# A change to a kernel

A Trainium2 kernel in raw Bass. Each change is traced through the code before it is run; then its result is given, and at the end why.

## The inputs

From the reference program:

~~~python
kernel_name = 'mk_adj_preln_d1_adj_r2_b00a43'
_drawn_inputs = setup_inputs
def setup_inputs(seed: int=0):
    np.random.seed(seed)
    _w = jnp.asarray
    def _rec_inputs():
        import jax
        import jax.numpy as jnp
        _gk = jax.random.key(seed)
        x = 0.0001732 + 1 * jax.random.normal(jax.random.fold_in(_gk, 1), (5120, 64), jnp.float32)
        _a = jax.random.bernoulli(jax.random.fold_in(_gk, 2), 0.00078125, (5120, 5120))
        _af = _a.astype(jnp.float32)
        _af = _af * jax.random.uniform(jax.random.fold_in(_gk, 3), (5120, 5120), jnp.float32, 0.05, 0.02)
        adj = _af
        return (x, adj)
    x, adj = _rec_inputs()
    def _L0_gnn_setup():
        import jax, jax.numpy as jnp
        import numpy as np
        N_USERS = 2048
        N_ITEMS = 3072
        EMB = 64
        LN_EPS = 1e-05
        key = jax.random.key(seed)
        ks = jax.random.split(key, 10)
        N = N_USERS + N_ITEMS
        ego = jax.random.normal(ks[0], (N, EMB), jnp.float32)
        adj = (jax.random.uniform(ks[1], (N, N), jnp.float32) < 0.01).astype(jnp.float32) * 0.02
        xav = float(np.sqrt(6.0 / (EMB + EMB)))
        W_u = jax.random.uniform(ks[2], (EMB, EMB), jnp.float32, -xav, xav)
        W_i = jax.random.uniform(ks[3], (EMB, EMB), jnp.float32, -xav, xav)
        diag_u = jax.random.uniform(ks[4], (N_USERS,), jnp.float32, 0.99, 1.01)
        diag_i = jax.random.uniform(ks[5], (N_ITEMS,), jnp.float32, 0.99, 1.01)
        par_u = jax.random.uniform(ks[6], (2,), jnp.float32, 0.0, 0.99)
        par_i = jax.random.uniform(ks[7], (2,), jnp.float32, 0.0, 0.99)
        ln_gamma = jnp.ones((EMB,), jnp.float32)
        ln_beta = jnp.zeros((EMB,), jnp.float32)
        return {'ego_embeddings': ego, 'adj': adj, 'W_u': W_u, 'diag_u': diag_u, 'par_u': par_u, 'W_i': W_i, 'diag_i': diag_i, 'par_i': par_i, 'ln_gamma': ln_gamma, 'ln_beta': ln_beta}
    _L0_gnn_all = _L0_gnn_setup()
    _L0_gnn_in = {k: v for k, v in _L0_gnn_all.items() if k in ('W_u', 'diag_u', 'par_u', 'W_i', 'diag_i', 'par_i', 'ln_gamma', 'ln_beta')}
    del _L0_gnn_all
    return {'x': x, 'adj': adj, 'L0_gnn_W_u': _L0_gnn_in['W_u'], 'L0_gnn_diag_u': _L0_gnn_in['diag_u'], 'L0_gnn_par_u': _L0_gnn_in['par_u'], 'L0_gnn_W_i': _L0_gnn_in['W_i'], 'L0_gnn_diag_i': _L0_gnn_in['diag_i'], 'L0_gnn_par_i': _L0_gnn_in['par_i'], 'L0_gnn_ln_gamma': _L0_gnn_in['ln_gamma'], 'L0_gnn_ln_beta': _L0_gnn_in['ln_beta']}
def setup_inputs(seed=0):
    import zlib
    import numpy as np
    out = dict(_drawn_inputs(seed))
    spreads = {'L0_gnn_ln_gamma': (1.0, 0.2), 'L0_gnn_ln_beta': (0.0, 0.1)}
    factors = {'L0_gnn_diag_u': 8.0, 'L0_gnn_W_i': 2.767, 'L0_gnn_diag_i': 8.0}
    for name, (base, spread) in spreads.items():
        noise = np.random.default_rng([zlib.crc32(name.encode()), seed]).standard_normal(out[name].shape)
        drawn = base * np.exp(spread * noise) if base else spread * noise
        out[name] = jnp.asarray(drawn.astype(out[name].dtype))
    for name, factor in factors.items():
        out[name] = (out[name] * factor).astype(out[name].dtype)
    return out
~~~

## The kernel

This version passes the check below.

~~~python
import concourse.bass as bass
from concourse import mybir
from contextlib import ExitStack
def gnn_layer_kernel(nc, x, adj, W_u, diag_u, par_u, W_i, diag_i, par_i, gamma, beta, out):
    fp32 = mybir.dt.float32
    ALU = mybir.AluOpType
    ACT = mybir.ActivationFunctionType
    AX = mybir.AxisListType
    P = 128
    Q = 32
    NQ = P // Q
    N, D = x.shape
    BANK = 512
    ROWS = BANK
    GROUPS = N // ROWS
    PAIRS = GROUPS // 2
    RB = ROWS // P
    WIDTH = 2 * BANK
    PANELS = N // WIDTH
    BLOCKS = WIDTH // P
    SEG = WIDTH // NQ
    RETAINED = 4
    RPAIRS = RETAINED // 2
    SPAIRS = PAIRS - RPAIRS
    RING = 6
    HELD_BACK = RETAINED - 1
    HELD_TILES = BLOCKS // 2
    EARLY = 4
    FIRST_LAG = 4
    USER_GROUPS = diag_u.shape[0] // ROWS
    USER_PAIRS = USER_GROUPS // 2
    USER_BLOCKS = USER_GROUPS * RB
    ALL_BLOCKS = GROUPS * RB
    UB = 2 * RB
    EPS = 1e-5
    ctx = ExitStack()
    with ctx:
        def sb(name, shape, dt=fp32):
            return ctx.enter_context(nc.sbuf_tensor(name, shape, dt))
        def pb(name, shape, dt=fp32):
            return ctx.enter_context(nc.psum_tensor(name, shape, dt))
        def sem(name):
            return ctx.enter_context(nc.semaphore(name))
        panel = sb("panel", [P, GROUPS, RB * WIDTH])
        x_sb = sb("x_sb", [P, ALL_BLOCKS, D])
        e_sb = sb("e_sb", [P, ALL_BLOCKS, D])
        at_ring = sb("at_ring", [P, RING, 2, ROWS])
        tT_sb = sb("tT_sb", [D, WIDTH])
        t_blocks = sb("t_blocks", [P, BLOCKS, D])
        t_strided = sb("t_strided", [P, BLOCKS, D])
        ident = sb("ident", [P, P])
        w_blk = sb("w_blk", [P, 2, P])
        c_blk = sb("c_blk", [P, P])
        cg_blk = sb("cg_blk", [P, P])
        diag_sb = sb("diag_sb", [P, ALL_BLOCKS])
        par_sb = sb("par_sb", [P, 2, 2])
        par_product = sb("par_product", [P, 2, 1])
        gamma_sb = sb("gamma_sb", [P, D])
        beta_sb = sb("beta_sb", [P, D])
        eps_sb = sb("eps_sb", [P, 1])
        root_warm = sb("root_warm", [P, 1])
        stats = sb("stats", [P, 2 * PAIRS, 5, UB])
        h_ps = [pb(f"h_ps{k}", [P, BANK]) for k in range(PAIRS)]
        tT_ps = pb("tT_ps", [P, BANK])
        tr_ps = [pb(f"tr_ps{k}", [P, BANK]) for k in range(2)]
        x_in = [sem(f"x_in{u}") for u in range(PAIRS)]
        diag_in = sem("diag_in")
        affine_in = sem("affine_in")
        w_in = sem("w_in")
        w_zeroed = sem("w_zeroed")
        eps_ready = sem("eps_ready")
        ident_ready = sem("ident_ready")
        c_ready = sem("c_ready")
        centred = sem("centred")
        squared = sem("squared")
        summed = sem("summed")
        rooted = sem("rooted")
        normed = sem("normed")
        root_warmed = sem("root_warmed")
        ego_ready = sem("ego_ready")
        ego_turned = sem("ego_turned")
        egoT_ready = sem("egoT_ready")
        y_ready = sem("y_ready")
        res_summed = sem("res_summed")
        res_ready = sem("res_ready")
        e_ready = sem("e_ready")
        h_zeroed = sem("h_zeroed")
        natural_in = [sem(f"natural_in{g}") for g in range(GROUPS)]
        second_in = [sem(f"second_in{g}") for g in range(GROUPS)]
        t_summed = sem("t_summed")
        tr_filled = sem("tr_filled")
        tr_emptied = sem("tr_emptied")
        tT_ready = sem("tT_ready")
        t_turned = sem("t_turned")
        t_ready = sem("t_ready")
        at_filled = sem("at_filled")
        at_used = sem("at_used")
        h_summed = sem("h_summed")
        hT_ready = sem("hT_ready")
        h_turned = sem("h_turned")
        out_ready = sem("out_ready")
        last_out_ready = sem("last_out_ready")
        out_normed = sem("out_normed")
        out_scaled = sem("out_scaled")
        stored = sem("stored")
        vstep = sem("vstep")
        pstep = sem("pstep")
        def slot_natural(g):
            return panel[:, g, :].rearrange("p (r c) -> p r c", r=RB)
        def slot_columns(g, b):
            return slot_natural(g)[:, :, b * P:(b + 1) * P]
        def slots_second(k, b, halves):
            pair = panel[:, 2 * k + halves.start:2 * k + halves.stop, :].rearrange("p g (m c b) -> p (g m) c b", c=Q, b=BLOCKS)
            return pair[:, :, :, b]
        def work(g, k):
            return panel[:, g, k * BANK:(k + 1) * BANK]
        def rows64(ap):
            return ap.rearrange("p (n d) -> p n d", d=D)
        def by_group(bank):
            return bank[:, :].rearrange("p (r h d) -> p h r d", h=2, d=D)
        def per_row(ap):
            return ap.rearrange("p (n o) -> p n o", o=1).to_broadcast([P, UB, D])
        def per_column(ap):
            return ap.rearrange("p (o d) -> p o d", o=1).to_broadcast([P, UB, D])
        def unit(t, u):
            return t[:, u * UB:(u + 1) * UB, :]
        def load_natural(eng, g, p):
            src = adj[g * ROWS:(g + 1) * ROWS, bass.ds(p * WIDTH, WIDTH)]
            eng.dma_start(slot_natural(g), src.rearrange("(p r) c -> p r c", p=P)).then_inc(natural_in[g], 16)
        def load_second(eng, g, p, quadrants):
            for q in quadrants:
                src = adj[g * ROWS:(g + 1) * ROWS, bass.ds(p * WIDTH + q * SEG, SEG)]
                dst = panel[q * Q:(q + 1) * Q, g, :].rearrange("p (m c) -> p m c", c=SEG)
                eng.dma_start(dst, src.rearrange("(m p) c -> p m c", p=Q)).then_inc(second_in[g], 16)
        EGO_SLOT = GROUPS - 1
        OUT_SLOT = 0
        block = ctx.enter_context(nc.Block())
        @block.sync
        def _(sp):
            def load_x(u):
                src = x[u * 2 * ROWS:(u + 1) * 2 * ROWS, :].rearrange("(g p r) d -> p g (r d)", p=P, r=RB)
                dst = unit(x_sb, u).rearrange("p (g r) d -> p g (r d)", r=RB)
                sp.dma_start(dst, src).then_inc(x_in[u], 16)
            load_x(0)
            load_natural(sp, 0, 0)
            sp.wait_ge(w_zeroed, 1)
            for s, W in enumerate((W_u, W_i)):
                for half in range(2):
                    sp.dma_start(w_blk[half * D:(half + 1) * D, s, half * D:(half + 1) * D], W[:, :]).then_inc(w_in, 16)
            for u in range(1, PAIRS):
                load_x(u)
            for g in range(1, GROUPS):
                if g == EGO_SLOT:
                    sp.wait_ge(e_ready, PAIRS)
                load_natural(sp, g, 0)
            def second_half_of_queue(p):
                for g in range(RETAINED, GROUPS):
                    sp.wait_ge(t_summed, p * GROUPS + (g + 1))
                    load_second(sp, g, p, range(0, NQ // 2))
            with sp.Fori(0, PANELS - 1) as p:
                second_half_of_queue(p)
                for g in range(GROUPS):
                    if g < RETAINED:
                        sp.wait_ge(h_summed, p * RPAIRS + (g // 2 + 1))
                    else:
                        sp.wait_ge(at_filled, p * (SPAIRS * BLOCKS) + (g // 2 - RPAIRS + 1) * BLOCKS)
                    load_natural(sp, g, p + 1)
            second_half_of_queue(PANELS - 1)
            for k in range(PAIRS):
                if k < PAIRS - 1:
                    sp.wait_ge(out_ready, k + 1)
                for half in range(2):
                    if k == PAIRS - 1:
                        sp.wait_ge(last_out_ready, half + 1)
                    g = 2 * k + half
                    dst = out[g * ROWS:(g + 1) * ROWS, :].rearrange("(p r) d -> p (r d)", p=P)
                    src = x_sb[:, g * RB:(g + 1) * RB, :].rearrange("p r d -> p (r d)")
                    sp.dma_start(dst, src).then_inc(stored, 16)
            sp.wait_ge(stored, 16 * 2 * PAIRS)
        @block.gpsimd
        def _(pool):
            pool.memset(w_blk[:, :, :], 0.0).then_inc(w_zeroed, 1)
            pool.memset(ident[:, :], 0.0).then_inc(pstep, 1)
            pool.wait_ge(pstep, 1)
            pool.affine_select(out=ident[:, :], in_=ident[:, :], compare_op=ALU.not_equal, fill=1.0,
                               base=0, pattern=[[-1, P]], channel_multiplier=1).then_inc(ident_ready, 1)
            for u in range(PAIRS):
                pool.wait_ge(ego_ready, u + 1)
                pool.tensor_tensor(unit(x_sb, u), unit(x_sb, u), unit(e_sb, u), ALU.add).then_inc(res_summed, 1)
            pool.wait_ge(affine_in, 16 * 2)
            for u in range(PAIRS):
                pool.wait_ge(res_summed, u + 1)
                pool.tensor_tensor(unit(x_sb, u), unit(x_sb, u), per_column(beta_sb[:, :]),
                                   ALU.add).then_inc(res_ready, 1)
            pool.memset(c_blk[:, :], 0.0).then_inc(pstep, 1)
            pool.wait_ge(pstep, 2)
            for half in range(2):
                pool.memset(c_blk[half * D:(half + 1) * D, half * D:(half + 1) * D], -1.0 / D).then_inc(pstep, 1)
            pool.wait_ge(pstep, 4)
            pool.wait_ge(ident_ready, 1)
            pool.tensor_tensor(c_blk[:, :], c_blk[:, :], ident[:, :], ALU.add).then_inc(pstep, 1)
            pool.wait_ge(pstep, 5)
            pool.tensor_tensor(cg_blk[:, :].rearrange("p (h d) -> p h d", h=2),
                               c_blk[:, :].rearrange("p (h d) -> p h d", h=2),
                               gamma_sb[:, :].rearrange("p (o d) -> p o d", o=1).to_broadcast([P, 2, D]),
                               ALU.mult).then_inc(c_ready, 1)
            for k in range(PAIRS - 1):
                c = rows64(work(OUT_SLOT, k % 2))
                pool.wait_ge(out_normed, 2 * k + 2)
                pool.tensor_tensor(c, c, per_column(gamma_sb[:, :]), ALU.mult).then_inc(out_scaled, 1)
                pool.wait_ge(out_scaled, k + 1)
                pool.tensor_tensor(unit(x_sb, k), unit(x_sb, k), c, ALU.add).then_inc(out_ready, 1)
        @block.scalar
        def _(act):
            for n, par in enumerate((par_u, par_i)):
                act.dma_start(par_sb[:, n, :], par.rearrange("(o n) -> o n", o=1).to_broadcast([P, 2])).then_inc(diag_in, 16)
            for blocks, diag in ((slice(0, USER_BLOCKS), diag_u), (slice(USER_BLOCKS, ALL_BLOCKS), diag_i)):
                act.dma_start(diag_sb[:, blocks].rearrange("p (g r) -> p g r", r=RB),
                              diag.rearrange("(g p r) -> p g r", p=P, r=RB)).then_inc(diag_in, 16)
            act.wait_ge(eps_ready, 1)
            nc.scalar.activation(root_warm[:, :], eps_sb[:, :], ACT.Sqrt).then_inc(root_warmed, 1)
            def squares(n):
                act.wait_ge(centred, n + 1)
                slot = EGO_SLOT if n < PAIRS else OUT_SLOT
                nc.scalar.activation(work(slot, 2 + n % 2), work(slot, n % 2), ACT.Square).then_inc(squared, 1)
            def root(n):
                act.wait_ge(summed, n + 1)
                nc.scalar.activation(stats[:, n, 3, :], stats[:, n, 2, :], ACT.Sqrt,
                                     bias=eps_sb[:, 0:1], scale=1.0 / D).then_inc(rooted, 1)
            def egoT_copy(u):
                act.wait_ge(ego_turned, u + 1)
                if u >= 2:
                    act.wait_ge(y_ready, u - 1)
                nc.scalar.activation(work(EGO_SLOT, 4 + u % 2), h_ps[u][:, :], ACT.Copy).then_inc(egoT_ready, 1)
            for u in range(PAIRS):
                squares(u)
                if u >= 2:
                    egoT_copy(u - 1)
                root(u)
                act.wait_ge(normed, u + 1)
                nc.scalar.activation(unit(e_sb, u), rows64(work(EGO_SLOT, u % 2)), ACT.Relu).then_inc(ego_ready, 1)
                if u == 0:
                    egoT_copy(0)
            egoT_copy(PAIRS - 1)
            for t, v in ((gamma_sb, gamma), (beta_sb, beta)):
                act.dma_start(t[:, :], v.rearrange("(o n) -> o n", o=1).to_broadcast([P, D])).then_inc(affine_in, 16)
            def slot_back(p, g, blocks=range(BLOCKS)):
                for b in blocks:
                    n = g * BLOCKS + b
                    act.wait_ge(tr_filled, p * (RETAINED * BLOCKS) + (n + 1))
                    src = tr_ps[n % 2][:, :].rearrange("c (r s p) -> c s p r", r=RB, s=RB)
                    dst = slot_columns(g, b).rearrange("c s (p r) -> c s p r", r=RB)
                    nc.scalar.activation(dst, src, ACT.Copy).then_inc(tr_emptied, 1)
            def load_second_half(p, g):
                act.wait_ge(t_summed, p * GROUPS + (g + 1))
                load_second(act, g, p, range(NQ // 2, NQ))
            with act.Fori(0, PANELS) as p:
                for g in range(HELD_BACK):
                    slot_back(p, g)
                slot_back(p, HELD_BACK, range(HELD_TILES))
                for g in range(RETAINED, GROUPS - 1):
                    load_second_half(p, g)
                act.wait_ge(t_summed, p * GROUPS + GROUPS)
                nc.scalar.activation(tT_sb[:, BANK:WIDTH], tT_ps[D:P, :], ACT.Copy).then_inc(tT_ready, 1)
                slot_back(p, HELD_BACK, range(HELD_TILES, BLOCKS))
                load_second_half(p, GROUPS - 1)
            def squares_h(k):
                n = PAIRS + k
                act.wait_ge(h_turned, k + 1)
                for half in range(2):
                    for r in range(RB):
                        j = half * RB + r
                        last = nc.scalar.activation(work(OUT_SLOT, 2)[:, j * D:(j + 1) * D],
                                                    by_group(tr_ps[k % 2])[:, half, r, :], ACT.Square,
                                                    accum_out=stats[:, n, 2, j:j + 1])
                last.then_inc(squared, 1)
                act.wait_ge(squared, n + 1)
                nc.scalar.activation(stats[:, n, 3, :], stats[:, n, 2, :], ACT.Sqrt,
                                     bias=eps_sb[:, 0:1], scale=1.0 / D).then_inc(rooted, 1)
            def hT_copy(k):
                if k < RPAIRS:
                    act.wait_ge(h_summed, (PANELS - 1) * RPAIRS + k + 1)
                else:
                    act.wait_ge(at_used, (PANELS - 1) * (SPAIRS * BLOCKS) + (k - RPAIRS + 1) * BLOCKS)
                if k >= 2:
                    act.wait_ge(h_turned, k - 1)
                nc.scalar.activation(work(OUT_SLOT, 4 + k % 2), h_ps[k][:, :], ACT.Copy).then_inc(hT_ready, 1)
            for k in range(PAIRS + 1):
                if k < PAIRS:
                    hT_copy(k)
                if 1 <= k < PAIRS:
                    squares_h(k - 1)
            n = 2 * PAIRS - 1
            act.wait_ge(h_turned, PAIRS)
            nc.scalar.activation(work(OUT_SLOT, 3).rearrange("p (h r d) -> p h r d", h=2, d=D),
                                 by_group(tr_ps[(PAIRS - 1) % 2]), ACT.Square).then_inc(squared, 1)
            act.wait_ge(summed, PAIRS + 1)
            nc.scalar.activation(stats[:, n, 3, :], stats[:, n, 2, :], ACT.Sqrt,
                                 bias=eps_sb[:, 0:1], scale=1.0 / D).then_inc(rooted, 1)
        @block.vector
        def _(dve):
            chain = [0]
            def link(ins):
                chain[0] += 1
                ins.then_inc(vstep, 1)
                dve.wait_ge(vstep, chain[0])
            nc.vector.memset(eps_sb[:, :], EPS).then_inc(eps_ready, 1)
            def centre(n, src, dst):
                link(nc.vector.reduce_sum(stats[:, n, 0, :], src, axis=AX.X))
                link(nc.vector.tensor_scalar(stats[:, n, 1, :], stats[:, n, 0, :], -1.0 / D, None, ALU.mult))
                nc.vector.tensor_tensor(dst, src, per_row(stats[:, n, 1, :]), ALU.add).then_inc(centred, 1)
            def square_sum(n, slot):
                dve.wait_ge(squared, n + 1)
                nc.vector.reduce_sum(stats[:, n, 2, :], rows64(work(slot, 2 + n % 2)), axis=AX.X).then_inc(summed, 1)
            def norm(n, slot):
                dve.wait_ge(rooted, n + 1)
                link(nc.vector.reciprocal(stats[:, n, 4, :], stats[:, n, 3, :]))
                c = rows64(work(slot, n % 2))
                return nc.vector.tensor_tensor(c, c, per_row(stats[:, n, 4, :]), ALU.mult)
            def e_rows(u):
                dve.wait_ge(y_ready, u + 1)
                y = rows64(h_ps[u][:, :])
                scaled = rows64(work(EGO_SLOT, 6))
                if u:
                    dve.wait_ge(e_ready, u)
                link(nc.vector.tensor_tensor(scaled, y, per_row(diag_sb[:, u * UB:(u + 1) * UB]), ALU.mult))
                dve.wait_ge(res_summed, u + 1)
                nc.vector.tensor_tensor(unit(e_sb, u), unit(e_sb, u), scaled, ALU.add).then_inc(e_ready, 1)
                nc.vector.memset(h_ps[u][:, :], 0.0).then_inc(h_zeroed, 1)
            for u in range(PAIRS + 1):
                if u < PAIRS:
                    dve.wait_ge(x_in[u], 16)
                    if u >= 2:
                        dve.wait_ge(ego_ready, u - 1)
                    centre(u, unit(x_sb, u), rows64(work(EGO_SLOT, u % 2)))
                    square_sum(u, EGO_SLOT)
                    norm(u, EGO_SLOT).then_inc(normed, 1)
                if u == 0:
                    dve.wait_ge(diag_in, 16 * 4)
                    link(nc.vector.tensor_tensor(par_product[:, :, :], par_sb[:, :, 0:1], par_sb[:, :, 1:2], ALU.mult))
                    for n, blocks in enumerate((slice(0, USER_BLOCKS), slice(USER_BLOCKS, ALL_BLOCKS))):
                        link(nc.vector.tensor_scalar(diag_sb[:, blocks], diag_sb[:, blocks], par_product[:, n, :],
                                                     None, ALU.mult))
                    e_rows(0)
                if u >= 2:
                    e_rows(u - 1)
            def take_tT(p):
                dve.wait_ge(t_summed, p * GROUPS + GROUPS)
                nc.vector.tensor_copy(tT_sb[:, 0:BANK], tT_ps[0:D, :]).then_inc(tT_ready, 1)
                take_t(p, 0, t_blocks)
            def take_t(p, n, t):
                dve.wait_ge(t_turned, 2 * p + (n + 1))
                nc.vector.tensor_copy(t[:, :, :], rows64(tT_ps[:, :])).then_inc(t_ready, 1)
            def wait_second(p, g):
                dve.wait_ge(second_in[g], p * (16 * NQ) + 16 * NQ)
            def turn_second(p, k, b, halves=slice(0, 2)):
                n = (k - RPAIRS) * BLOCKS + b
                if n >= RING:
                    dve.wait_ge(at_used, p * (SPAIRS * BLOCKS) + (n + 1 - RING))
                turned = nc.vector.transpose(at_ring[:, n % RING, halves, :].rearrange("p g (m c) -> p (g m) c", c=Q),
                                             slots_second(k, b, halves))
                if halves.stop == 2:
                    turned.then_inc(at_filled, 1)
            with dve.Fori(0, PANELS - 1) as p:
                take_tT(p)
                for k in range(RPAIRS, PAIRS):
                    wait_second(p, 2 * k)
                    wait_second(p, 2 * k + 1)
                    for b in range(BLOCKS):
                        if (k, b) == (RPAIRS, EARLY):
                            take_t(p, 1, t_strided)
                        turn_second(p, k, b)
            def scaled_rows(n, bank, half, dst):
                rstd = stats[:, n, 4, half * RB:(half + 1) * RB].rearrange("p (r o) -> p r o", o=1)
                return nc.vector.tensor_tensor(dst.rearrange("p (h r) d -> p h r d", h=2)[:, half, :, :],
                                               by_group(bank)[:, half, :, :], rstd.to_broadcast([P, RB, D]), ALU.mult)
            def norm_h(k):
                n = PAIRS + k
                dve.wait_ge(rooted, n + 1)
                link(nc.vector.reciprocal(stats[:, n, 4, :], stats[:, n, 3, :]))
                if k >= 2:
                    dve.wait_ge(out_ready, k - 1)
                for half in range(2):
                    scaled_rows(n, tr_ps[k % 2], half, rows64(work(OUT_SLOT, k % 2))).then_inc(out_normed, 1)
            last = PANELS - 1
            take_tT(last)
            for k in range(RPAIRS, PAIRS - 1):
                wait_second(last, 2 * k)
                wait_second(last, 2 * k + 1)
                if k == RPAIRS + 1:
                    norm_h(0)
                for b in range(BLOCKS):
                    if (k, b) == (RPAIRS, EARLY):
                        take_t(last, 1, t_strided)
                    turn_second(last, k, b)
            norm_h(1)
            for half in range(2):
                wait_second(last, 2 * k + 2 + half)
                for b in range(RING // 2):
                    turn_second(last, PAIRS - 1, b, slice(half, half + 1))
            for b in range(RING // 2, BLOCKS):
                turn_second(last, PAIRS - 1, b)
            for k in range(2, PAIRS - 1):
                norm_h(k)
            n = 2 * PAIRS - 1
            dve.wait_ge(squared, n + 1)
            nc.vector.reduce_sum(stats[:, n, 2, :], rows64(work(OUT_SLOT, 3)), axis=AX.X).then_inc(summed, 1)
            dve.wait_ge(rooted, n + 1)
            link(nc.vector.reciprocal(stats[:, n, 4, :], stats[:, n, 3, :]))
            dve.wait_ge(h_turned, PAIRS + 1)
            dve.wait_ge(res_ready, PAIRS)
            for half in range(2):
                g = GROUPS - 2 + half
                link(scaled_rows(n, tT_ps, half, rows64(work(OUT_SLOT, 6))))
                nc.vector.tensor_tensor(x_sb[:, g * RB:(g + 1) * RB, :], x_sb[:, g * RB:(g + 1) * RB, :],
                                        rows64(work(OUT_SLOT, 6))[:, half * RB:(half + 1) * RB, :],
                                        ALU.add).then_inc(last_out_ready, 1)
        @block.tensor
        def _(pe):
            def turn_ego(u):
                pe.wait_ge(ego_ready, u + 1)
                for j in range(RB):
                    last = nc.tensor.transpose(h_ps[u][:, j * P:(j + 1) * P],
                                               e_sb[:, u * UB + 2 * j:u * UB + 2 * j + 2, :], ident[:, :])
                last.then_inc(ego_turned, 1)
            def times_W(u):
                pe.wait_ge(egoT_ready, u + 1)
                for j in range(RB):
                    last = nc.tensor.matmul(h_ps[u][:, j * P:(j + 1) * P],
                                            work(EGO_SLOT, 4 + u % 2)[:, j * P:(j + 1) * P],
                                            w_blk[:, 0 if u < USER_PAIRS else 1, :], start=True, stop=True)
                last.then_inc(y_ready, 1)
            def turn_tiles(p, g, blocks):
                for b in blocks:
                    n = g * BLOCKS + b
                    if n >= 2:
                        pe.wait_ge(tr_emptied, p * (RETAINED * BLOCKS) + (n - 1))
                    for rb in range(RB):
                        last = nc.tensor.transpose(tr_ps[n % 2][:, rb * P:(rb + 1) * P],
                                                   slot_columns(g, b)[:, rb, :], ident[:, :])
                    last.then_inc(tr_filled, 1)
            def tiles_beside(g):
                if 1 <= g <= HELD_BACK:
                    return g - 1, range(BLOCKS)
                if g == RETAINED:
                    return HELD_BACK, range(HELD_TILES)
                return None, ()
            def sum_t(p, g, turned, blocks):
                pe.wait_ge(natural_in[g], p * 16 + 16)
                for rb in range(RB):
                    for half in range(2):
                        last = nc.tensor.matmul(tT_ps[half * D:(half + 1) * D, :], e_sb[:, g * RB + rb, :],
                                                slot_natural(g)[:, rb, half * BANK:(half + 1) * BANK],
                                                start=(g == 0 and rb == 0),
                                                stop=(g == GROUPS - 1 and rb == RB - 1))
                    if rb == RB - 1:
                        last.then_inc(t_summed, 1)
                    turn_tiles(p, turned, blocks[len(blocks) * rb // RB:len(blocks) * (rb + 1) // RB])
            def turn_t(columns):
                for b in range(BLOCKS):
                    last = nc.tensor.transpose(tT_ps[:, b * D:(b + 1) * D], columns(b), ident[0:D, 0:D])
                last.then_inc(t_turned, 1)
            def finish_t(p):
                turn_tiles(p, HELD_BACK, range(HELD_TILES, HELD_TILES + 1))
                pe.wait_ge(tT_ready, 2 * p + 2)
                turn_tiles(p, HELD_BACK, range(HELD_TILES + 1, HELD_TILES + 2))
                turn_t(lambda b: tT_sb[:, b * P:(b + 1) * P])
                turn_tiles(p, HELD_BACK, range(HELD_TILES + 2, BLOCKS))
            def rows_of_h(k):
                pe.wait_ge(hT_ready, k + 1)
                if k >= 2:
                    pe.wait_ge(out_normed, 2 * (k - 1))
                if k == 0:
                    pe.wait_ge(c_ready, 1)
                rows = work(OUT_SLOT, 4 + k % 2).rearrange("d (p r) -> d r p", r=RB)
                for matrix, bank in ((c_blk, tr_ps[k % 2]), (cg_blk, tT_ps))[:1 if k < PAIRS - 1 else 2]:
                    for rb in range(RB):
                        last = nc.tensor.matmul(bank[:, rb * P:(rb + 1) * P], rows[:, rb, :], matrix[:, :],
                                                start=True, stop=True)
                    last.then_inc(h_turned, 1)
            def sum_h(p, k, between=None):
                if k == 0:
                    pe.wait_ge(t_ready, 2 * p + 1)
                if k == RPAIRS:
                    pe.wait_ge(t_ready, 2 * p + 2)
                if k < RPAIRS:
                    pe.wait_ge(tr_emptied, p * (RETAINED * BLOCKS) + (2 * k + 2) * BLOCKS)
                for b in range(BLOCKS):
                    if b == BLOCKS // 2 and between is not None:
                        rows_of_h(between)
                    n = (k - RPAIRS) * BLOCKS + b
                    if k >= RPAIRS:
                        pe.wait_ge(at_filled, p * (SPAIRS * BLOCKS) + (n + 1))
                    for half in range(2):
                        if k < RPAIRS:
                            t, tile = t_blocks, slot_columns(2 * k + half, b)
                        else:
                            t, tile = t_strided, at_ring[:, n % RING, half, :]
                        last = nc.tensor.matmul(h_ps[k][half * D:(half + 1) * D, :], t[:, b, :], tile,
                                                start=False, stop=True, skip_group_check=True)
                    if k >= RPAIRS:
                        last.then_inc(at_used, 1)
                if k < RPAIRS:
                    last.then_inc(h_summed, 1)
                if k == 0:
                    turn_t(lambda b: tT_sb[:, :].rearrange("d (c b) -> d c b", b=BLOCKS)[:, :, b])
            pe.wait_ge(ident_ready, 1)
            turn_ego(0)
            pe.wait_ge(w_in, 16 * 4)
            times_W(0)
            for g in range(GROUPS):
                if 1 <= g < PAIRS:
                    turn_ego(g)
                if 2 <= g <= PAIRS:
                    times_W(g - 1)
                if g % 2 == 0:
                    pe.wait_ge(e_ready, g // 2 + 1)
                sum_t(0, g, *tiles_beside(g - FIRST_LAG))
            finish_t(0)
            pe.wait_ge(h_zeroed, PAIRS)
            with pe.Fori(0, PANELS - 1) as p:
                for k in range(PAIRS):
                    sum_h(p, k)
                for g in range(GROUPS):
                    sum_t(p + 1, g, *tiles_beside(g))
                finish_t(p + 1)
            for k in range(PAIRS):
                sum_h(PANELS - 1, k, k - 1 if k else None)
            rows_of_h(PAIRS - 1)
_INS = ['x', 'adj', 'L0_gnn_W_u', 'L0_gnn_diag_u', 'L0_gnn_par_u', 'L0_gnn_W_i', 'L0_gnn_diag_i',
        'L0_gnn_par_i', 'L0_gnn_ln_gamma', 'L0_gnn_ln_beta']
_OUTS = [((5120, 64), 'float32')]
def kernel(**inputs):
    import numpy as _np
    import concourse.bacc as _bacc
    from concourse import mybir as _mybir
    from concourse.bass_utils import run_bass_kernel_spmd as _run
    nc = _bacc.Bacc("TRN2", target_bir_lowering=False, num_devices=1,
                    dynamic_dma_scratch_size=1024)
    arrays, args = {}, []
    for name in _INS:
        a = _np.ascontiguousarray(inputs[name])
        arrays[f"in_{name}_dram"] = a
        args.append(nc.dram_tensor(f"in_{name}_dram", a.shape, _mybir.dt.from_np(a.dtype), kind="ExternalInput").ap())
    for i, (shape, dtype) in enumerate(_OUTS):
        dt = _mybir.dt.from_np(_np.dtype(dtype))
        args.append(nc.dram_tensor(f"out_{i}_dram", shape, dt, kind="ExternalOutput").ap())
    gnn_layer_kernel(nc, *args)
    r = _run(nc, [arrays], core_ids=[0])
    return r.results[0]["out_0_dram"]
~~~

## The check

Each version is built for the chip and then run in the instruction-level simulator with its race detector on. The run must end, and the outputs must be finite and agree with the reference within bounds. A version can fail by a data race, a semaphore race, a deadlock, NaN or inf, wrong values, a read of memory that it has not written, or a refusal by the build. The simulator fills memory that was never written with NaN and refuses most reads of bytes that still belong to an earlier tile.

## Change 1, to the kernel above

~~~diff
--- before.py
+++ after.py
@@ -19,14 +19,14 @@
     PANELS = N // WIDTH
     BLOCKS = WIDTH // P
     SEG = WIDTH // NQ
-    RETAINED = 4
+    RETAINED = 6
     RPAIRS = RETAINED // 2
     SPAIRS = PAIRS - RPAIRS
     RING = 6
     HELD_BACK = RETAINED - 1
     HELD_TILES = BLOCKS // 2
     EARLY = 4
-    FIRST_LAG = 4
+    FIRST_LAG = 2
     USER_GROUPS = diag_u.shape[0] // ROWS
     USER_PAIRS = USER_GROUPS // 2
     USER_BLOCKS = USER_GROUPS * RB
~~~

### Trace

1. Hunk lines:
 - `RETAINED = 4` becomes 6: `RPAIRS` 2→3, `SPAIRS` 3→2, `HELD_BACK` 3→5. This touches `panel` slots 4 and 5, `at_ring`, `tr_ps`, and the counts of `tr_filled`, `tr_emptied`, `at_filled`, `at_used`, `h_summed`, `second_in`.
 - `FIRST_LAG = 4` becomes 2: it moves the turning of retained tiles in panel 0's `sum_t(0, g, *tiles_beside(g - FIRST_LAG))`.
 - Constants: GROUPS=10, PAIRS=5, RB=4, BLOCKS=8, PANELS=5, HELD_TILES=4. No buffer shape depends on the changed names, so space is unchanged.

2. Are all 48 retained tiles of a panel turned? In the steady loop, `tiles_beside(g)` for g=1..5 gives slots 0..4 and g=6 gives slot 5, blocks 0..3. `finish_t` turns blocks 4, 5, then 6..7. In panel 0 the argument is g−2: g=3..7 turn slots 0..4, g=8 turns slot 5's first half, and g=9 gives 7, hence `None, ()`. The count is 40+4+4=48 = RETAINED*BLOCKS. ACT drains 5*8+4+4=48. The counts agree.

3. Is a slot turned before its data has arrived? Slot 0 is turned inside `sum_t(0, 3)`, and PE has already passed `pe.wait_ge(natural_in[g], p * 16 + 16)` for g=0. Every slot is turned at a later g than its own sum. This closes.

4. Can ACT empty the banks as early as g=3? PE in panel 0 runs `if 1 <= g < PAIRS: turn_ego(g)` before `sum_t(0, g, ...)`. At g=3 it issues `turn_ego(3)`, `times_W(2)`, then `sum_t(0, 3, 0, range(8))`. After rb=0 the slice `blocks[0:2]` turns n=0 and n=1 with no wait. After rb=1 the slice `blocks[2:4]` begins at n=2, where `if n >= 2: pe.wait_ge(tr_emptied, p * (RETAINED * BLOCKS) + (n - 1))` asks for `tr_emptied >= 1`.

5. Who increments `tr_emptied`? Only `slot_back`, in ACT's `act.Fori(0, PANELS)`. ACT reaches that loop after the whole ego prologue, including `egoT_copy(PAIRS - 1)`, i.e. u=4, which starts with `act.wait_ge(ego_turned, u + 1)`: `ego_turned >= 5`. ACT's instructions come in one strict FIFO by the Trainium skill's tensor engine page, so `slot_back(0, 0)` cannot pass that wait.

6. Who brings `ego_turned` to 5? `last.then_inc(ego_turned, 1)` in `turn_ego(u)`: u=0 before the loop, then u=1, 2, 3, 4 at g=1, 2, 3, 4. The fifth is issued at g=4, after all of `sum_t(0, 3, ...)`. When PE stands at n=2, `ego_turned` is at most 4. PE waits for `tr_emptied >= 1` from ACT, and ACT waits for `ego_turned >= 5` from PE. Could PE run ahead? The skill's reorder window covers only the weight load pulled ahead; matmuls keep program order, and a sequencer wait blocks what follows. The cycle does not open.

7. Does the old lag avoid this? With FIRST_LAG=4 the first turning is at g=5, after `turn_ego(4)` at g=4, so ACT could leave its prologue. The new lag is what closes the cycle.

8. Does PE get as far as g=3? At g=2 it needs `e_ready >= 2`. `times_W(1)` has just been issued and DVE's `e_rows(1)` runs in its u=2 trip, after `ego_ready >= 1` and its own normalisation; ACT's u=2 trip supplies `squared`, runs `egoT_copy(1)` (`ego_turned >= 2`, given at g=1), and then `root`. At g=3 `times_W(2)` needs `egoT_ready >= 3`, copied in ACT's u=3 trip with `ego_turned >= 3` (g=2) and `y_ready >= 1`. g=3 is odd, so there is no `e_ready` wait. `sp` loads natural slots 1..8 without needing e_ready. PE reaches the stall.

9. Remaining places, steady state: `sp` waits on `h_summed` for g<6 up to p*3+3, and on `at_filled` for g=6..9 as p*16+8 and p*16+16; both match the producers. Ring use is 16 tiles per panel with six slots, guarded by `at_used`.

10. Tail on DVE: `for k in range(RPAIRS, PAIRS - 1)` is now `range(3, 4)`, while `if k == RPAIRS + 1` asks for k=4. `norm_h(0)` is therefore never issued, and `for k in range(2, PAIRS - 1)` does not supply it either. `out_normed` loses two increments: 6 in all against the pool's `2 * k + 2` = 8 at k=3, so that wait can never be met, and pool's k=0 would take pair 1's increments for pair 0's. This is a second fault, reached only if panel 0 finished.

11. Ranking: the PE/ACT cycle in panel 0 is certain on every schedule and comes long before the tail. The lost `norm_h(0)` would also end in an unmet wait. No earlier race appears among the touched lines. The forecast is a deadlock: PE at tile n=2 of slot 0 on `tr_emptied`, ACT at `egoT_copy(4)` on `ego_turned`.

Verdict before the run: it deadlocks (chance of passing: 2 in 100).

### Result

The version deadlocked.

~~~text
DeadlockException: Deadlock detected!
simulate(): machine quiescent with 40 timeline(s) still parked — deadlock:
  core 0 I-1008: parked on SemWait { wait: SyncWait { sync_type: semaphore, id: 148, ant_name: Some("tr_emptied"), wait_mode: sem_ge_imm, wait_value: Some(1), wait_reg: None }, receive_overhead_ns: 29 }
  core 0 I-260: parked on SemWa
~~~

## Trying a fix

Step 6 found it: the printed wait, I-1008 on `tr_emptied` for 1, is PE at tile 2; the message is cut after I-260. `FIRST_LAG` must be 3: above 2 for `turn_ego(4)`, at most 3 for slot 5. Step 10's lost `norm_h(0)` needs a guard at `RPAIRS`.

~~~diff
--- before.py
+++ after.py
@@ -27,5 +27,5 @@
     HELD_TILES = BLOCKS // 2
     EARLY = 4
-    FIRST_LAG = 2
+    FIRST_LAG = 3
     USER_GROUPS = diag_u.shape[0] // ROWS
     USER_PAIRS = USER_GROUPS // 2
@@ -388,5 +388,5 @@
                 wait_second(last, 2 * k)
                 wait_second(last, 2 * k + 1)
-                if k == RPAIRS + 1:
+                if k == RPAIRS:
                     norm_h(0)
                 for b in range(BLOCKS):
~~~

Turning now starts at g=4, after `turn_ego(4)`, and slot 5's first half falls on g=9, so 44 tiles plus `finish_t`'s 4 make 48. `norm_h(0)` precedes pair 3's tiles: its `rooted` needs only PE's `sum_h` of pairs 0 and 1, so no cycle arises, and `rows_of_h(2)` gets `out_normed` 2. The eight increments return. The remaining risk is an unseen race where the tail's pair order moved against the `tr_ps` banks; `hT_ready` appears to order them. Chance of passing: 88 in 100.

The patched version passed the check.

The run confirms both hunks together, though neither was tested alone, and the patched version was not run on a chip. The patch cures both faults and keeps `RETAINED = 6`. It gives up one trip of the earlier turning, which starts at g=4 instead of g=3. "needs a guard at `RPAIRS`" is too narrow: by the code, `norm_h(0)` could also stand after the loop, just before `norm_h(1)`.

## Why change 1 failed

The first rule comes from the code: an engine's wait must not stand ahead, in its own stream, of the increment that the awaited producer still needs. Before the change `FIRST_LAG = 4` kept this by putting the first turning at g=5, behind `turn_ego(4)`.

The second rule is that a call guarded by a loop index must have that index in its range. With `RPAIRS` = 2 the tail's `range(2, 4)` reached k=3, so `norm_h(0)` was issued.

The Trainium skill's debugging page names unsatisfiable semaphore waits as a cause of hangs, and its tensor engine page lets only weight loads move ahead, so a chip would hang too.

The trace in hindsight. The forecast was right. Steps 4 to 6 decided it, and the printed wait value confirms the place.

Step 10's second fault recounts correctly: three calls of `norm_h` give 6 increments of `out_normed` against pool's 8. No run showed it, since panel 0 stalled first, and the patched version mends it in the same try. The kernel before the change does not have it: four calls give 8. In the patched version the guard `k == RPAIRS` is met at k=3, and the four calls give 8 again.

To carry over. When a change starts a semaphore-throttled stage earlier in one engine's stream, list what the draining engine must still finish before its first drain, and check that every increment it needs from the first engine is issued before the first throttled wait. When a loop's bounds move, check that every guard on its index is still reached.
